# A change to a kernel

A Trainium2 kernel in raw Bass. Each change is traced through the code before it is run; then its result is given, and at the end why.

## The inputs

From the reference program:

~~~python
kernel_name = 'mk_gps_d4_gnn_r16_1f8160'
~~~

The reference program's inputs, by name, type and shape:

~~~text
x: float32 [3125, 256]
src: int32 [50000]
dst: int32 [50000]
edge_weight: float32 [50000]
L0_gnn_W: float32 [256, 256]
L0_gnn_att_src: float32 [4, 64]
L0_gnn_att_dst: float32 [4, 64]
L0_gnn_bias: float32 [256]
L0_gnn_gamma: float32 [256]
L0_gnn_beta: float32 [256]
L0_mix_w_qkv: float32 [256, 768]
L0_mix_b_qkv: float32 [768]
L0_mix_kln_g: float32 [32]
L0_mix_kln_b: float32 [32]
L0_mix_vln_g: float32 [32]
L0_mix_vln_b: float32 [32]
L0_mix_w1: float32 [256, 256]
L0_mix_b1: float32 [256]
L0_mix_w2: float32 [256, 256]
L0_mix_b2: float32 [256]
L0_ffn_gate_w: float32 [256, 8]
L0_ffn_gate_b: float32 [8]
L0_ffn_W1: float32 [8, 256, 512]
L0_ffn_b1: float32 [8, 512]
L0_ffn_W2: float32 [8, 512, 256]
L0_ffn_b2: float32 [8, 256]
L1_gnn_c1_w1: float32 [256, 256]
L1_gnn_c1_b1: float32 [256]
L1_gnn_c1_w2: float32 [256, 256]
L1_gnn_c1_b2: float32 [256]
L1_gnn_c1_g: float32 [256]
L1_gnn_c1_b: float32 [256]
L1_gnn_bn1_g: float32 [256]
L1_gnn_bn1_b: float32 [256]
L1_gnn_c2_w1: float32 [256, 256]
L1_gnn_c2_b1: float32 [256]
L1_gnn_c2_w2: float32 [256, 256]
L1_gnn_c2_b2: float32 [256]
L1_gnn_c2_g: float32 [256]
L1_gnn_c2_b: float32 [256]
L1_gnn_bn2_g: float32 [256]
L1_gnn_bn2_b: float32 [256]
L1_mix_W_qkv: float32 [256, 384]
L1_mix_W_out: float32 [128, 256]
L1_mix_b_out: float32 [256]
L1_ffn_Wg: float32 [256, 8]
L1_ffn_bg: float32 [8]
L1_ffn_bias: float32 [8]
L1_ffn_W1: float32 [8, 256, 512]
L1_ffn_b1: float32 [8, 512]
L1_ffn_W2: float32 [8, 512, 256]
L1_ffn_b2: float32 [8, 256]
L2_gnn_W: float32 [256, 256]
L2_gnn_att_src: float32 [8, 32]
L2_gnn_att_dst: float32 [8, 32]
L2_gnn_bias: float32 [256]
L2_gnn_gamma: float32 [256]
L2_gnn_beta: float32 [256]
L2_mix_W_qkv: float32 [256, 768]
L2_mix_b_qkv: float32 [768]
L2_mix_W_out: float32 [256, 256]
L2_mix_b_out: float32 [256]
L2_ffn_attention_mask: float32 [8, 1, 1, 256]
L2_ffn_wr: float32 [256, 1]
L2_ffn_br: float32 [1]
L2_ffn_w1: float32 [256, 1024]
L2_ffn_b1: float32 [1024]
L2_ffn_w2: float32 [1024, 256]
L2_ffn_b2: float32 [256]
L3_gnn_W1: float32 [256, 512]
L3_gnn_b1: float32 [512]
L3_gnn_W2: float32 [512, 512]
L3_gnn_b2: float32 [512]
L3_gnn_W3: float32 [512, 256]
L3_gnn_b3: float32 [256]
L3_mix_wq: float32 [256, 256]
L3_mix_wk: float32 [256, 256]
L3_mix_wv: float32 [256, 256]
L3_mix_wo: float32 [256, 256]
L3_mix_bo: float32 [256]
L3_mix_ln_k_g: float32 [64]
L3_mix_ln_k_b: float32 [64]
L3_mix_ln_v_g: float32 [64]
L3_mix_ln_v_b: float32 [64]
L3_ffn_Wr: float32 [256, 8]
L3_ffn_br: float32 [8]
L3_ffn_ln_g: float32 [8, 256]
L3_ffn_ln_b: float32 [8, 256]
L3_ffn_W1: float32 [8, 256, 1024]
L3_ffn_b1: float32 [8, 1024]
L3_ffn_W2: float32 [8, 1024, 256]
L3_ffn_b2: float32 [8, 256]
~~~

## The kernel

This version passes the check below. Parts that the changes do not touch are left out, as marked.

~~~python
import numpy as np
import concourse.bass as bass
from concourse import mybir
from contextlib import ExitStack
F32 = mybir.dt.float32
BF16 = mybir.dt.bfloat16
U16 = mybir.dt.uint16
I32 = mybir.dt.int32
ALU = mybir.AluOpType
ACT = mybir.ActivationFunctionType
AX = mybir.AxisListType.X
N, D, E = 3125, 256, 50000
# ... lines 13 to 26 left out
    def put(self, name, *key, by=1):
        v = self.value[name] = self.value.get(name, 0) + by
        assert v < 32000, name
        if key:
            self.steps[key] = (name, v)
        return self.sem(name), by
    def land(self, name, *key):
        return self.put(name, *key, by=16)
    def of(self, *key):
        name, v = self.steps.get(key, ("none", 1))
        return self.sem(name), v
# ... lines 38 to 50 left out
        before, self.held[i], self.where[key] = self.held[i], key, i
        return self.aps[i], before
    def of(self, *key):
        return self.aps[self.where.get(key, 0)]
# ... lines 55 to 65 left out
def rows(v, n):
    return v.rearrange("(t p) f -> p t f", p=n)
SPANS = ((0, 112), (112, P))
def program(nc, inp, out):
    ctx = ExitStack()
    book = Book(lambda name: ctx.enter_context(nc.semaphore(name)))
    put, land, of, last = book.put, book.land, book.of, book.last
    arena = ctx.enter_context(nc.sbuf_tensor("arena", [128, WORDS], F32))
# ... lines 74 to 105 left out
    XT = at(S0, 2, N, p=128)
# ... lines 107 to 125 left out
    XNT, SUM = dd("XNT", [N + 256, D + 8]), dd("SUM", [N + 256, D])
# ... lines 127 to 129 left out
    def consts_pool(e):
# ... lines 131 to 153 left out
        e.iota(nowhere.bitcast(I32), pattern=[[1, 1]], base=N + 1, channel_multiplier=1).then_inc(*put("const"))
# ... lines 155 to 164 left out
    def clear_sp(e):
        for v, d in ((XNT, 88), (SUM, 128)):
            dst = v[N:N + 256, :].rearrange("(a b) (c d) -> a (b c) d", b=2, d=d)
# ... lines 168 to 205 left out
    def turn_pe(e, g, src, ready, gate=None):
        for c, (n0, w) in enumerate(CH):
            for kk in range(2):
# ... lines 209 to 211 left out
                for i in range(w // P):
                    t = n0 // P + i
                    if kk == 0:
                        e.wait_ge(*of(*ready(t)))
# ... lines 216 to 311 left out
    def l0_keys_sp(e):
# ... lines 313 to 316 left out
        for v, name in zip(m0b, ("bk0", "bv0")):
            e.dma_start(v, vec_n(name)).then_inc(*land("mix_w"))
        for v, name in zip(m0prm, ("kln_g", "kln_b", "vln_g", "vln_b")):
# ... lines 320 to 332 left out
        for ps, before in pair:
# ... lines 334 to 346 left out
    def l0_keys_act(e):
        g = "m0"
        for u in range(len(UNITS) + 1):
            if u < len(UNITS):
                v, vv, tt, tv, s2, s3, gg, bb = unit0(u)
                e.wait_ge(*of(g, "centred", u))
                if u > 1:
                    e.wait_ge(*of(g, "summed", u - 2))
# ... lines 355 to 364 left out
    def l0_keys_dve(e):
# ... lines 366 to 383 left out
        def spread(u):
            v, vv, tt, tv, s2, s3, gg, bb = unit0(u)
            e.wait_ge(*of(g, "squared", u))
            e.tensor_reduce(s2, tv, AX, ALU.add).then_inc(*put("mix_v", g, "summed", u))
# ... lines 388 to 404 left out
        for k in range(2):
            e.scalar_tensor_tensor(out=m0kvs[:, k, :], in0=banks.of(g, "kvs", k)[:, 0:128], scalar=1.0 / N, in1=bmask32,
# ... lines 407 to 502 left out
    def l3_mix_sp(e):
        for i, name in ((1, "wkT"), (2, "wvT"), (0, "wqT")):
            e.dma_start(m3W[i], mat(inp[name])).then_inc(*land("mix_w"))
        for v, name in zip(m3prm, ("ln_k_g", "ln_k_b", "ln_v_g", "ln_v_b")):
# ... lines 507 to 564 left out
    def l3_mix_act(e):
        g = "m3"
        def squares(u):
            v, vv, tt, tv, s2, s3, gg, bb = unit3(u)
            for t in range(UNITS[u][0], UNITS[u][0] + 5):
                if u == t == 0:
                    e.wait_ge(*of("d3a", "u", T - 1))
# ... lines 572 to 574 left out
            if u > 1:
                e.wait_ge(*of(g, "summed", u - 2))
# ... lines 577 to 606 left out
    def l3_mix_dve(e):
        g = "m3"
        def spread(u):
# ... lines 610 to 612 left out
            e.tensor_reduce(s2, tv, AX, ALU.add).then_inc(*put("heads_v", g, "summed", u))
# ... lines 614 to 633 left out
        for k in range(2):
            yield U3 * len(UNITS) + 26 + k
            e.wait_ge(*of(g, "kvsum", k))
            e.scalar_tensor_tensor(out=m3kvs[:, k, :], in0=banks.of(g, "kvs", k)[:, 0:128], scalar=1.0 / N, in1=bmask64,
# ... lines 638 to 646 left out
    m1kT = at(S0 + 19050, N, p=128)
# ... lines 648 to 677 left out
        ps, before = banks.take(g, "ctx", **HIGH)
# ... lines 679 to 711 left out
    def l1_mix_act(e):
# ... lines 713 to 717 left out
        e.wait_ge(*of("c1a", "table"))
# ... lines 719 to 798 left out
    def l2_mix_pe(e):
        g, acc = "m2", {}
        def keys(b):
# ... lines 802 to 808 left out
            for j in range(5):
# ... lines 810 to 819 left out
                e.matmul(acc[2][0:1, 0:D], ones[0:P, 0:1], m2sq[t % 5], start=(t == 0), stop=(t == T - 1)).then_inc(
                    *put("mix_p", g, "summed", t))
# ... lines 822 to 874 left out
    def l2_mix_act(e):
        g = "m2"
        def keys(b):
            ts = range(5 * b, 5 * b + 5)
            for t in ts:
                yield c_kv(t) + 5
                e.wait_ge(*of(g + "v", "mm", t))
                if t > 9:
                    e.wait_ge(*of(g, "summed", t - 10))
# ... lines 884 to 890 left out
            for j, t in enumerate(ts):
# ... lines 892 to 897 left out
                if t > 4:
                    e.wait_ge(*of(g, "summed", t - 5))
# ... lines 900 to 942 left out
    def l2_mix_dve(e):
# ... lines 944 to 954 left out
        def keys(b):
            for t in range(5 * b, 5 * b + 5):
                yield c_kv(t) + 2
                e.wait_ge(*of(g + "k", "mm", t))
                if t > 9:
                    e.wait_ge(*of(g, "summed", t - 10))
# ... lines 961 to 981 left out
        def norms():
            c = c_kv(T - 1)
            yield c + 35
            e.wait_ge(*of(g, "summed", T - 1))
# ... lines 986 to 996 left out
            e.tensor_scalar(m2cn[:, 4:6], m2cn[:, 2:4], float(N) ** -0.5, None, ALU.mult).then_inc(*put("mix_v"))
# ... lines 998 to 1098 left out
    def gate_sp(e, m):
        e.dma_start(gateW, mat(inp[m.gate_w])).then_inc(*land("moe_w", m.g, "gate"))
        for v, name in zip(m.gb, m.biases):
            e.dma_start(v, vec_n(name)).then_inc(*land("moe_w", m.g, "loads"))
    def moe_sp(e, m):
        g = m.g
        def begin():
            for t0 in range(0, T, 5):
                for a, b in SPANS:
                    e.dma_start(rows(SUM[0:N, :], P)[a:b, t0:t0 + 5, :], X[a:b, t0:t0 + 5, :]).then_inc(
# ... lines 1109 to 1111 left out
        for t0 in range(0, T, 5):
# ... lines 1113 to 1115 left out
            for a, b in SPANS:
                e.dma_start(rows(XNT[0:N, :], P)[a:b, t0:t0 + 5, 0:D], XN[a:b, t0:t0 + 5, :]).then_inc(
                    *land("moe_t", g, "table"))
        e.wait_ge(*of(g, "cw"))
        for a, b in SPANS:
            e.dma_start(rows(XNT[0:N, :], P)[a:b, :, D:D + 8], m.cw[a:b]).then_inc(*land("moe_t", g, "table"))
# ... lines 1122 to 1124 left out
        def weights(k):
# ... lines 1126 to 1129 left out
            e.dma_start(m.W[i], inp[m.pre + "_pack"][bass.ds(v, 1), :, :].rearrange("o p f -> p (o f)")).then_inc(
# ... lines 1131 to 1133 left out
            e.dma_start(m.b2[i], inp[m.pre + "_b2"][bass.ds(v, 1), :].rearrange("o f -> (o f)").partition_broadcast(128)
# ... lines 1135 to 1137 left out
        e.wait_ge(*of(g, "summed", NT - 1))
        for i, t0 in enumerate(range(0, T, 5)):
# ... lines 1140 to 1144 left out
            else:
                for a, b in SPANS:
                    e.dma_start(X[a:b, t0:t0 + 5, :], rows(SUM[0:N, :], P)[a:b, t0:t0 + 5, :]).then_inc(
# ... lines 1148 to 1150 left out
    def moe_pool(e, m):
        g = m.g
        def fetch(k):
            if k < NT:
# ... lines 1155 to 1158 left out
                for j in range(2):
                    e.indirect_dma_start(out=m.XR[i][:, j, :], out_offset=None, in_=XNT[:, :],
                                         in_offset=bass.IndirectOffsetOnAxis(ap=m.ridi[:, 2 * k + j:2 * k + j + 1], axis=0)
                                         ).then_inc(*land("moe_x%d" % i, g, "x", k))
        e.wait_ge(*of(g, "table"))
        e.wait_ge(*of(g, "rows"))
# ... lines 1165 to 1167 left out
        for k in range(NT):
            fetch(k + 3)
            e.wait_ge(*of(g, "y", k))
            if k:
                e.wait_ge(*of(g, "summed", k - 1))
            for j in range(2):
                e.indirect_dma_start(out=SUM[:, :], out_offset=bass.IndirectOffsetOnAxis(
                    ap=m.ridi[:, 2 * k + j:2 * k + j + 1], axis=0), in_=m.Y[k % 2][:, j, :], in_offset=None,
                    compute_op=ALU.add).then_inc(*land("moe_add", g, "summed", k))
# ... lines 1177 to 1185 left out
        ps, before = banks.take(g, "rows_")
# ... lines 1187 to 1268 left out
    def moe_dve(e, m):
# ... lines 1270 to 1297 left out
        e.tensor_copy(m.R.rearrange("p t e -> p (t e)"), banks.of(g, "R")[0:P, 0:200]).then_inc(*put("moe_v", g, "R"))
# ... lines 1299 to 1340 left out
        settle(e, e.tensor_scalar(m.rid[:, 0:NT], second, float(N), 128.0, ALU.is_ge, ALU.mult), "moe_v")
        settle(e, e.tensor_tensor(second, second, m.rid[:, 0:NT], ALU.add), "moe_v")
        settle(e, e.tensor_copy(m.ridi, m.rno), "moe_v", g, "rows")
        book.steps[g, "rows_"] = book.steps[g, "rows"]
# ... lines 1345 to 1363 left out
        def results(k):
# ... lines 1365 to 1367 left out
            if k > 1:
                e.wait_ge(*of(g, "summed", k - 2))
# ... lines 1370 to 1384 left out
    f2row, f2jk = at(F2 + 543, N), at(F2 + 3668, N)
# ... lines 1386 to 1396 left out
    def l2_ffn_sp(e):
# ... lines 1398 to 1400 left out
        e.dma_start(f2row, row_of(0, 0, N).partition_broadcast(P)).then_inc(*land("row", "f2", "row"))
# ... lines 1402 to 1404 left out
        ps, before = banks.take(g, "wT")
# ... lines 1406 to 1439 left out
    def l2_ffn_dve(e):
# ... lines 1441 to 1450 left out
        for ci, (n0, w) in enumerate(CH):
            t0, t1 = n0 // P, (n0 + w) // P
            for t in range(t0, t1):
# ... lines 1454 to 1459 left out
                e.tensor_scalar(f2jk[:, lo:N], f2row[:, lo:N], sc, None, ALU.is_gt, ALU.add,
# ... lines 1461 to 1477 left out
    KC = 416
    NB, PB = 400, 40
    ROWS = KC // 4
    eidx, edl, ew = at(Q0, KC, p=128, dt=I32), at(Q0 + 416, KC, p=128), at(Q0 + 832, KC, p=128)
# ... lines 1482 to 1510 left out
    pPAD = at(p0 + 31640, KC, 6, p=128)
# ... lines 1512 to 1519 left out
    def prep_pool(e):
# ... lines 1521 to 1529 left out
        for x in pX:
            e.wait_ge(*last("prep_g"))
            e.memset(x[96:128, :, 0:2 * T], 0.0).then_inc(*put("prep_g", "p", "blank"))
        for b in range(NB):
# ... lines 1534 to 1539 left out
            e.indirect_dma_start(out=REC[:, :], out_offset=bass.IndirectOffsetOnAxis(ap=ADR[:, b:b + 1], axis=0),
                                 in_=VAL[:, b, :], in_offset=None).then_inc(*land("sort%d" % (b % 8), "p", "moved", b))
        for i in range(8):
            e.wait_ge(*of("p", "moved", NB - 1 - i))
    def edges_sp(e):
# ... lines 1545 to 1548 left out
        for a, b in SPANS:
            e.dma_start(X[a:b], rows(inp["x"], P)[a:b]).then_inc(*land("x", "x"))
    def prep_sp(e):
        e.wait_ge(*of("p", "pad"))
        e.dma_start(REC[0:128 * KC, :].rearrange("(p k) c -> p (k c)", p=128), pPAD.rearrange("p k c -> p (k c)")).then_inc(
            *land("prep_pad", "p", "padded"))
        e.wait_ge(*of("p", "one"))
        e.dma_start(LIFT[2].rearrange("(q r) c -> r q c", r=100), pONES).then_inc(*land("prep_rows", "p", "rows"))
        for i, dsts in enumerate(((LROW,), (LIFT[1], LIFT[3]), (LIFT[0], LIFT[4]))):
            e.wait_ge(*of("p", "rowout", i))
            for dst in dsts:
                e.dma_start(dst.rearrange("(q r) c -> r q c", r=100), pROW[i]).then_inc(*land("prep_rows", "p", "rows"))
        e.wait_ge(*of("p", "rows"))
        e.wait_ge(*of("p", "blank"))
# ... lines 1563 to 1590 left out
        all_, before = banks.take("p", "count", lo=7, hi=8)
# ... lines 1592 to 1600 left out
                e.wait_ge(*of(*before))
            e.wait_ge(*of("p", "sl", c))
            for j in range(20):
                ins = e.matmul(ps[0:P, j * T:(j + 1) * T], pSL[c % 2][:, j, :], pST[:, c * 20 + j, :], start=True, stop=True)
            ins.then_inc(*put("prep_p", "p", "histmm", c))
            if c:
                count(c - 1)
        count(NB // 20 - 1)
        e.wait_ge(*of("p", "count"))
        for key, lhs in (("tot", ones[0:P, :]), ("up", upper)):
            ps, before = banks.take("p", key, lo=0, hi=7)
            if before:
                e.wait_ge(*of(*before))
            e.matmul(ps[0:lhs.shape[1], 0:T], lhs, ncnt, start=True, stop=True).then_inc(*put("prep_p", "p", key + "mm"))
        for n in range(NB // 2):
            i, r = n // 20, n % 20
            if r == 0:
                e.wait_ge(*of("p", "lifted", i))
                e.wait_ge(*of("p", "lo", i))
            if n > 7:
                e.wait_ge(*of("p", "pairs", n - 8))
            for j in range(2):
                b = 2 * r + j
                ins = e.matmul(banks.aps[n % 8][0:P, 175 * j:175 * j + 175], pZ[i % 2][:, b, :], pX[i % 2][:, b, :],
                               start=True, stop=True)
            ins.then_inc(*put("prep_p", "p", "pairsmm", n))
    def prep_act(e):
        for i in range(3):
            e.wait_ge(*of("p", "rowmm", i))
            e.activation(pROW[i].rearrange("p q c -> p (q c)"), banks.of("p", "rowout", i)[0:100, 0:500], ACT.Copy).then_inc(
                *put("prep_s", "p", "rowout", i))
        e.activation(pIDB, ident[0:P, 0:P], ACT.Copy).then_inc(*put("prep_s"))
        for c in range(NB // 20):
            e.wait_ge(*of("p", "histmm", c))
            if c > 1:
                e.wait_ge(*of("p", "countmm", c - 2))
            h = banks.of("p", "hist", c)[0:P, 0:500]
            e.activation(pHC[c % 2], h, ACT.Copy).then_inc(*put("prep_s", "p", "small", c))
            e.activation(pHB[c // 2][:, :, 1 + c % 2 * 20:21 + c % 2 * 20], h.rearrange("p (j t) -> p t j", t=T), ACT.Copy).then_inc(
                *put("prep_s", "p", "hist", c))
        e.wait_ge(*of("p", "deg"))
        e.activation(ndinv, ndinv, ACT.Sqrt).then_inc(*put("prep_s", "p", "root"))
        e.wait_ge(*of("p", "blank"))
        for i in range(NB // PB):
            e.wait_ge(*of("p", "scan", i))
            if i > 1:
                e.wait_ge(*of("p", "pairsmm", 20 * i - 21))
            e.activation(pX[i % 2][0:P, :, 0:T], pHB[i][:, :, 0:PB].rearrange("p t b -> p b t"), ACT.Copy
                         ).then_inc(*put("prep_s", "p", "hi", i))
    def prep_dve(e):
        for v in (iotaL, iotaP):
            e.wait_ge(*of("p", "iotas"))
            settle(e, e.tensor_copy(v, v.bitcast(I32)), "prep_v")
        e.tensor_copy(etid, etidi).then_inc(*put("prep_v"))
        e.memset(pPAD, 0.0).then_inc(*put("prep_v"))
        e.memset(VAL, 0.0).then_inc(*put("prep_v"))
        e.memset(pRANK, 0.0).then_inc(*put("prep_v"))
# ... lines 1658 to 1663 stand in the diff
        for c, src in ((5, pDI), (2, pW), (0, pSI)):
            ins = e.tensor_copy(VAL[0:P, :, c], src)
            ins.then_inc(*put("prep_v"))
        e.wait_ge(*last("prep_v"))
        def split(val, t, l, key):
            settle(e, e.tensor_scalar(t, val, 0.008, -0.496, ALU.mult, ALU.add), "prep_v")
            settle(e, e.tensor_scalar(t, t, MAGIC, None, ALU.add), "prep_v")
            settle(e, e.tensor_scalar(t, t, MAGIC, None, ALU.subtract), "prep_v")
            settle(e, e.scalar_tensor_tensor(out=l, in0=t, scalar=-125.0, in1=val, op0=ALU.mult, op1=ALU.add), "prep_v",
                   "p", key)
        split(VAL[0:P, :, 5], pT, pL, "tl")
        settle(e, e.tensor_scalar(pCT, pT, -12.0, None, ALU.add), "prep_v")
        settle(e, e.scalar_tensor_tensor(out=pNS, in0=pCT, scalar=-0.5, in1=pCT, op0=ALU.mult, op1=ALU.mult),
               "prep_v", "p", "lifts")
        e.tensor_tensor(pST, bcast(iotaL[0:P, 0:T], NB), bcast(pT, T, 2), ALU.is_equal).then_inc(*put("prep_v", "p", "st"))
        for c in range(NB // 20):
            if c > 1:
                e.wait_ge(*of("p", "histmm", c - 2))
            elif c == 0:
                e.wait_ge(*of("p", "padded"))
            e.tensor_tensor(pSL[c % 2], bcast(iotaL[0:P, :], 20), bcast(pL[:, c * 20:(c + 1) * 20], P, 2),
                            ALU.is_equal).then_inc(*put("prep_v", "p", "sl", c))
        split(VAL[0:P, :, 0], VAL[0:P, :, 4], VAL[0:P, :, 3], "sltl")
        e.tensor_copy(VAL[0:P, :, 1], pL).then_inc(*put("prep_v"))
        e.wait_ge(*of("p", "rowmm", 2))
        e.memset(pSLOT, 0.0).then_inc(*put("prep_v"))
        def onehot(j):
            i, r = j // 2, j % 2
            if i < NB // PB:
                e.wait_ge(*of("p", "piece", j))
                if i > 1:
                    e.wait_ge(*of("p", "pairsmm", 20 * i - 21))
                bs = slice(20 * r, 20 * r + 20)
                e.tensor_scalar(pX[i % 2][0:P, bs, 2 * T:], pLR[r], iotaP[0:P, :], None, ALU.is_equal).then_inc(*put("prep_v"))
                e.tensor_scalar(pZ[i % 2][0:P, bs, :], pLR[r], iotaP[0:P, :], None, ALU.is_equal).then_inc(
                    *put("prep_v", "p", "onehot", j))
        def scan(i):
            if i < NB // PB:
                v = pHB[i].rearrange("p t b -> p (t b)")
                settle(e, e.tensor_copy(pHB[i][:, :, 0], pHB[i - 1][:, :, PB] if i else pBASE[0:P, :]), "prep_v")
                settle(e, e.tensor_tensor_scan(v, pS0.rearrange("p t b -> p (t b)"), v, 0.0, ALU.mult, ALU.add), "prep_v",
                       "p", "scan", i)
        def low(i):
            if i < NB // PB:
                x = pX[i % 2]
                e.wait_ge(*of("p", "hi", i))
                e.tensor_tensor(x[0:P, :, T:2 * T], pHB[i][:, :, 0:PB].rearrange("p t b -> p b t"),
                                x[0:P, :, 0:T], ALU.subtract).then_inc(*put("prep_v", "p", "lo", i))
        e.wait_ge(*of("p", "hist", NB // 20 - 1))
        e.wait_ge(*of("p", "countmm", NB // 20 - 1))
        settle(e, e.tensor_reduce(ncnt, banks.of("p", "count")[0:P, 0:500].rearrange("p (j t) -> p t j", t=T), AX, ALU.add),
               "prep_v", "p", "count")
        e.tensor_scalar(nempty, ncnt, 0.0, None, ALU.is_equal).then_inc(*put("prep_v"))
        e.tensor_scalar(ndinv, ncnt, 1.0, None, ALU.add).then_inc(*put("prep_v", "p", "deg"))
        e.wait_ge(*of("p", "totmm"))
        settle(e, e.tensor_scalar(pNCH, banks.of("p", "tot")[:, 0:T], 1.0 / 128, 127.0 / 256, ALU.mult, ALU.add), "prep_v",
               "p", "tot")
        settle(e, e.tensor_scalar(pNCH, pNCH, MAGIC, None, ALU.add), "prep_v")
        settle(e, e.tensor_scalar(pNCH, pNCH, MAGIC, None, ALU.subtract), "prep_v")
        settle(e, e.tensor_tensor_scan(pCS, ones[:, 0:T], pNCH, 0.0, ALU.mult, ALU.add), "prep_v")
        e.wait_ge(*of("p", "upmm"))
        settle(e, e.tensor_copy(pUP[0:P, :], banks.of("p", "up")[0:P, 0:T]), "prep_v", "p", "up")
        settle(e, e.tensor_tensor(pTOT, pCS, pNCH, ALU.subtract), "prep_v")
# ... lines 1727 to 1755 left out
                settle(e, e.tensor_tensor(s, s, pRANK[:, bs], ALU.add), "prep_v")
                settle(e, e.tensor_scalar(c1, s, 1.0 / 128, -127.0 / 256, ALU.mult, ALU.add), "prep_v")
                settle(e, e.tensor_scalar(c1, c1, MAGIC, None, ALU.add), "prep_v")
                settle(e, e.tensor_scalar(c1, c1, MAGIC, None, ALU.subtract), "prep_v")
                settle(e, e.scalar_tensor_tensor(out=s, in0=c1, scalar=-128.0, in1=s, op0=ALU.mult, op1=ALU.add), "prep_v")
                settle(e, e.scalar_tensor_tensor(out=s, in0=s, scalar=float(KC), in1=c1, op0=ALU.mult, op1=ALU.add), "prep_v")
                settle(e, e.tensor_copy(ADR[0:P, bs], s), "prep_v", "p", "address", n // 10)
        e.wait_ge(*of("p", "root"))
        e.reciprocal(ndinv, ndinv).then_inc(*put("prep_v"))
        settle(e, e.tensor_copy(pSLOT_K, etid), "prep_v")
        settle(e, e.tensor_scalar(etid, pSLOT_K, pCS[:, 0:1], None, ALU.is_ge), "prep_v")
# ... lines 1767 to 1769 left out
        settle(e, e.tensor_scalar(eTK, etid[0:T, :], iotaP[0:T, :], None, ALU.is_equal), "prep_v", "p", "tiles")
# ... lines 1771 to 1777 left out
    def order_sp(e):
# ... lines 1779 to 1790 left out
        for i, dst in enumerate((SLR, STR, DLR)):
            e.wait_ge(*of("o", "row", i))
            e.dma_start(dst, rROW[i]).then_inc(*land("order_r", "o", "rows"))
        e.wait_ge(*of("o", "rows"))
# ... lines 1795 to 1813 left out
        ps, before = banks.take("o", "rb")
# ... lines 1815 to 1820 left out
        ins.then_inc(*put("order_p", "o", "rbmm"))
        e.wait_ge(*of("o", "ends"))
        ps, before = banks.take("o", "ends2")
        if before:
            e.wait_ge(*of(*before))
        for i in range(4):
            ins = e.matmul(ps[0:8, i * ROWS:(i + 1) * ROWS], rB[i], ident[0:ROWS, 0:ROWS] if i < 2 else J104, start=True,
                           stop=True)
        ins.then_inc(*put("order_p", "o", "endsmm"))
    def order_act(e):
        for i in range(3):
            e.wait_ge(*of("o", "rowmm", i))
            e.activation(rROW[i], banks.of("o", "row", i)[0:ROWS, :], ACT.Copy).then_inc(*put("order_s", "o", "row", i))
    def order_dve(e):
        e.memset(rEDGE[:, 0:1], -7.0).then_inc(*put("order_v"))
        e.memset(rEDGE[:, 1:2], -9.0).then_inc(*put("order_v", "o", "edge"))
        e.wait_ge(*of("o", "rec"))
        e.tensor_copy(eidx, rREC[:, :, 0]).then_inc(*put("order_v"))
        e.tensor_copy(edl, rREC[:, :, 1]).then_inc(*put("order_v"))
        e.tensor_copy(ew, rREC[:, :, 2]).then_inc(*put("order_v"))
        e.wait_ge(*of("o", "rowmm", 3))
        e.tensor_copy(rDST, banks.of("o", "row", 3)[0:ROWS, :]).then_inc(*put("order_v", "o", "row", 3))
        e.wait_ge(*of("o", "near"))
        e.wait_ge(*last("order_v"))
        e.tensor_tensor(rPREV, rDST, rPREV, ALU.not_equal).then_inc(*put("order_v", "o", "firstrow"))
        e.tensor_tensor(rNEXT, rDST, rNEXT, ALU.not_equal).then_inc(*put("order_v", "o", "nebrow"))
        e.wait_ge(*last("order_v"))
        e.tensor_scalar(sRf, rPREV, -BIG, None, ALU.mult).then_inc(*put("order_v"))
        for key, dst in (("first", efirst), ("neb", rNEb)):
            e.wait_ge(*of("o", key + "mm"))
            e.tensor_copy(dst.rearrange("p (r g) -> p g r", g=4), banks.of("o", key)[:, 0:KC].rearrange(
                "p (g r) -> p g r", g=4)).then_inc(*put("order_v", "o", key))
        e.wait_ge(*of("o", "rbmm"))
        settle(e, e.tensor_scalar(sRb, banks.of("o", "rb")[0:ROWS, :], -BIG, None, ALU.mult), "order_v", "o", "rb")
        for i, src in enumerate((sRf, sRb)):
            e.tensor_copy(rB[2 * i], src[:, 0:1].broadcast_to([ROWS, 8])).then_inc(*put("order_v"))
            settle(e, e.tensor_reduce(rB[2 * i + 1][:, 0:1], src, AX, ALU.min), "order_v")
            settle(e, e.tensor_copy(rB[2 * i + 1][:, 1:8], rB[2 * i + 1][:, 0:1].broadcast_to([ROWS, 7])), "order_v", "o",
                   "ends")
        e.memset(sRf[:, 0:1], -BIG).then_inc(*put("order_v"))
        e.memset(sRb[:, 0:1], -BIG).then_inc(*put("order_v"))
        e.wait_ge(*of("o", "endsmm"))
        for i in range(4):
            e.tensor_copy(sB[i], banks.of("o", "ends2")[0:8, i * ROWS:(i + 1) * ROWS]).then_inc(
                *put("order_v", "o", "ends2"))
    RING, SRING = 6, 4
    PASSES = []
    class Pass:
        def __init__(self, g, table, width, acc, ring, weight=None, factor=None, extra=None):
            self.g, self.table, self.width, self.acc0 = g, table, width, acc
            self.weight, self.factor, self.extra = weight, factor, extra
            self.heads = 0 if factor is None else factor.shape[1]
            self.full = width + self.heads
            self.G = [at(ring + i * self.full, self.full, p=128) for i in range(RING)]
            self.S = [at(ring + RING * self.full + i * P, P, p=128) for i in range(SRING)]
            self.acc = at(acc, T, self.full)
            self.end = ring + RING * self.full + SRING * P
    def pass_begin_dve(e, m):
# ... lines 1879 to 1891 stand in the diff
        for k in range(KC):
            upto(k)
            ps, before = banks.take(m.g, "added", k, **(room or {}))
            if before:
                e.wait_ge(*of(*before))
            e.wait_ge(*of(m.g, "onehot", k))
            if m.heads:
                e.wait_ge(*of(m.g, "extra", k))
                e.wait_ge(*of(m.g, "weighed", k))
            else:
                e.wait_ge(*of(m.g, "rows", k))
            e.matmul(ps[0:P, 0:m.full], m.S[k % SRING], m.G[k % RING], start=True, stop=True).then_inc(
                *put("pass_p", m.g, "summed", k))
        upto(9 * KC)
    def pass_act(e, m, steps=None):
        upto = beside(steps)
        for k in range(KC):
            upto(k)
            if k >= RING:
                e.wait_ge(*of(m.g, "summed", k - RING))
            e.activation(m.G[k % RING][:, m.width:m.full], m.extra[:, :, k], ACT.Copy).then_inc(
                *put("pass_s", m.g, "extra", k))
        upto(9 * KC)
    def pass_dve(e, m, steps=None):
        upto = beside(steps)
        offs = []
        def onehot(k):
            if k < KC:
                if k >= SRING:
                    e.wait_ge(*of(m.g, "summed", k - SRING))
                if m.weight is None:
                    ins = e.tensor_scalar(m.S[k % SRING], iotaL, edl[:, k:k + 1], None, ALU.is_equal)
                else:
                    ins = e.tensor_scalar(m.S[k % SRING], iotaL, edl[:, k:k + 1], m.weight[:, k:k + 1], ALU.is_equal,
                                          ALU.mult)
                ins.then_inc(*put("pass_v", m.g, "onehot", k))
        def weigh(k):
            c = m.width // m.heads
            v = m.G[k % RING][:, 0:m.width].rearrange("p (h c) -> p h c", c=c)
            e.wait_ge(*of(m.g, "rows", k))
            e.tensor_tensor(v, v, bcast(m.factor[:, :, k], c, 2), ALU.mult).then_inc(*put("pass_v", m.g, "weighed", k))
        def add(k):
            if k % 16 == 0:
                offs[:] = [0] * 16 if e is count else nc.values_load_multi_w_load_instructions(
                    etidi[0:1, k:k + 16], engines=(mybir.EngineType.DVE,), min_val=0, max_val=(T - 1) * m.full,
                    skip_runtime_bounds_check_because="a tile's number, 0 to 24, times the width of a tile")[1]
            o = arena[0:P, bass.ds(offs[k % 16] + m.acc0, m.full)]
            e.wait_ge(*of(m.g, "summed", k))
            if k:
                e.wait_ge(*of(m.g, "added", k - 1))
            e.tensor_tensor(o, banks.of(m.g, "added", k)[0:P, 0:m.full], o, ALU.add).then_inc(*put("pass_v", m.g, "added", k))
        e.wait_ge(*last("pass_v"))
        onehot(0)
        onehot(1)
        lag = 2 if m.heads else 1
        for k in range(KC + lag):
            upto(k)
# ... lines 1949 to 1955 left out
    class Gat:
        def __init__(self, g, pre, H, C, eps, w0):
            self.g, self.pre, self.H, self.C, self.eps = g, pre, H, C, eps
            self.table = dd("TAB" + g, [N, H * (C + 1)])
# ... lines 1960 to 1992 left out
            self.run = Pass(g, self.table, H * (C + 1), B, 6400, factor=self.ex, extra=self.fm)
# ... lines 1994 to 1997 left out
    def source_loads_sp(e, a):
        e.dma_start(a.W[:, :, 0:D], mat(inp[a.pre + "_W"])).then_inc(*land("gat_w"))
        for v, name in zip(a.att, ("_att_src", "_att_dst")):
            e.dma_start(v, inp[a.pre + name].rearrange("a b -> (a b)").partition_broadcast(128)).then_inc(
                *land("gat_w", a.g, "loads"))
    def source_sp(e, a):
        e.wait_ge(*of(a.g, "ones"))
        for t0 in range(0, T, 5):
            e.wait_ge(*of(a.g, "out", t0 + 4))
            e.wait_ge(*of(a.g, "out", t0 + 3))
            for p, q in SPANS:
                e.dma_start(rows(a.table, P)[p:q, t0:t0 + 5, :], a.h1[p:q, t0:t0 + 5].rearrange("p t h c -> p t (h c)")
                            ).then_inc(*land("gat_t", a.g, "table"))
# ... lines 2011 to 2039 left out
    def logits_sp(e, a):
        for i in range(KC // 16):
            if i > 2:
                e.wait_ge(*of(a.g, "looked", i - 3))
            if i == 2:
                e.wait_ge(*of(a.g, "table"))
                for x in (1, 2):
                    e.wait_ge(*of(a.g, "adx", 6 * a.H - x))
            for j, src in enumerate((SLR, DLR, STR)):
                if j == 2:
                    e.wait_ge(*of(a.g, "blank", i % 3))
# ... lines 2051 to 2141 left out
    def logits_dve(e, a):
# ... lines 2143 to 2151 left out
        for n in range(3):
            if n == 2:
                e.wait_ge(*of(a.g, "table"))
            e.memset(a.pieces[n][2], 0.0).then_inc(*put("logit_v", a.g, "blank", n))
# ... lines 2156 to 2162 left out
        e.wait_ge(*of(a.g, "table"))
# ... lines 2164 to 2210 left out
        ps, before = banks.take(a.g, "in", 2)
# ... lines 2212 to 2245 left out
    def largest_dve(e, a):
        H, marks = a.H, (sRf, sRb)
        for v, r in zip(a.open, marks):
# ... lines 2249 to 2293 left out
    def rows_sp(e, a, free=None):
# ... lines 2295 to 2298 left out
        e.wait_ge(*of(a.g, "table"))
        for t0 in range(0, T, 5):
            for p, q in SPANS:
                e.dma_start(a.h1[p:q, t0:t0 + 5].rearrange("p t h c -> p t (h c)"), rows(a.table, P)[p:q, t0:t0 + 5, :]
# ... lines 2303 to 2337 left out
                o = a.out[:, t, :].rearrange("p (h c) -> p h c", c=C)
                e.tensor_tensor(o, a.h1[:, t, :, 0:C], bcast(exs[:, t, :], C, 2), ALU.mult).then_inc(*put("join_v"))
            e.wait_ge(*last("join_v"))
            for t in range(T):
                o = a.out[:, t, :].rearrange("p (h c) -> p h c", c=C)
                e.tensor_tensor(o, o, v[:, t, :, 0:C], ALU.add).then_inc(*put("join_v"))
            e.wait_ge(*last("join_v"))
            for t in range(T):
                o = a.out[:, t, :].rearrange("p (h c) -> p h c", c=C)
                e.tensor_tensor(o, o, bcast(den[:, t, :], C, 2), ALU.mult).then_inc(*put("join_v"))
            e.wait_ge(*last("join_v"))
            for t in range(T):
                e.tensor_tensor(a.out[:, t, :], a.out[:, t, :], a.bi, ALU.add).then_inc(*put("join_v", a.g, "biased", t))
        norm_tiles_dve(e, a.g + "n", a.out, a.out, by=lambda t: (a.g, "biased", t))
        for t0 in range(0, T, 5):
            v, xv = a.out[:, t0:t0 + 5, :], X[:, t0:t0 + 5, :]
            for t in range(t0, t0 + 5):
                e.wait_ge(*of(a.g + "n", "tile", t))
            settle(e, e.tensor_tensor(v, v, bcast(a.ga, 5), ALU.mult), "join_v")
            e.tensor_tensor(xv, xv, v, ALU.add).then_inc(*put("join_v", a.g, "joined", t0 // 5))
    pIDB2 = at(6400, 126, dt=BF16)
    TAB = dd("TAB", [N, D])
    c1h = at(S0 + 6250, T, D)
    c1acc0 = S0 + 12650
    c1acc = at(c1acc0, T, D)
    c1h2 = at(S0 + 19050, 2, N, p=128)
    C1 = S0 + 25300
    c1w = [at(C1 + 512 * i, 2, D, p=128) for i in range(4)]
    c1bias = [at(C1 + 2048 + 256 * i, D) for i in range(2)]
    C1NAMES = ("c1_b2", "c1_g", "c1_b", "bn1_g", "bn1_b", "c2_b2", "c2_g", "c2_b", "bn2_g", "bn2_b")
    c1p = {name: at(C1 + 2560 + 2 * i, 2, p=128) for i, name in enumerate(C1NAMES)}
    C1B = C1 + 2580
    bns, bnm = at(C1B, 2 * len(CH), 6, p=128), at(C1B + 300, 2, 2, p=128)
    bnsc, bnsh, bntm = (at(C1B + 304 + 2 * i, 2, p=128) for i in range(3))
    c1ag = [at(C1B + 312 + i * 1000, 2, 500, p=128) for i in range(2)]
    c1pass = {g: Pass(g, TAB, D, c1acc0, C1B + 2312, weight=ew) for g in ("c1a", "c1b")}
    assert c1pass["c1a"].end <= Q0, c1pass["c1a"].end
    def table_sp(e, g, table, src, done):
        for t0 in range(0, T, 5):
            for t in range(t0, t0 + 5):
                e.wait_ge(*of(*done(t)))
            for a, b in SPANS:
                e.dma_start(rows(table, P)[a:b, t0:t0 + 5, :], src[a:b, t0:t0 + 5, :]).then_inc(*land("table", g, "table"))
    def l1_first_sp(e):
        e.dma_start(c1w[0], mat(inp["L1_gnn_c1_w1"])).then_inc(*land("conv_f"))
        e.dma_start(c1bias[0], vec_n("L1_gnn_c1_b1")).then_inc(*land("conv_f", "c1a", "weights"))
    def l1_gnn_sp(e):
        l1_mix_sp(e)
        for v, name in zip(c1w[1:], ("c1_w2", "c2_w1", "c2_w2")):
            e.dma_start(v, mat(inp["L1_gnn_" + name])).then_inc(*land("conv_w"))
        e.dma_start(c1bias[1], vec_n("L1_gnn_c2_b1")).then_inc(*land("conv_w"))
        for name in C1NAMES:
            vec_t(e, c1p[name], inp["L1_gnn_" + name]).then_inc(*land("conv_w", "c1", "loads"))
        for g in ("c1a", "c1b"):
            table_sp(e, g, TAB, c1h, lambda t: (g, "relu", t))
    def l1_gnn_pool(e):
        for g in ("c1a", "c1b"):
            if g == "c1b":
                e.wait_ge(*of("c1a", "turn", len(CH) - 1, 1))
            e.memset(c1acc, 0.0).then_inc(*put("conv_g", g, "zero"))
            pass_pool(e, c1pass[g], (g, "table"))
    def conv_pe(e, g, src, wa, wb, bias, ready=None, steps=None):
        e.wait_ge(*of(*(("c1", "loads") if ready else (g, "weights"))))
        for ci, (n0, w) in enumerate(CH):
            if ready:
                for k in range(2):
                    e.wait_ge(*of(ready, "done", k, ci))
            lin_n_pe(e, g, src, 2, wa, D, range(n0 // P, (n0 + w) // P), bias=bias[0:1, :], sem="conv_p")
        pass_pe(e, c1pass[g], steps, LOW if steps else None)
        e.wait_ge(*of("c1", "loads"))
        e.wait_ge(*of(g, "added", KC - 1))
        for ci, (n0, w) in enumerate(CH):
            i = ci % 2
            for kk in range(2):
                ps, before = banks.take(g, "turned", ci, kk)
                if before:
                    e.wait_ge(*of(*before))
                for j in range(w // P):
                    ins = e.transpose(ps[:, j * P:(j + 1) * P], c1acc[:, n0 // P + j, kk * 128:(kk + 1) * 128],
                                      ident[0:P, 0:P])
                ins.then_inc(*put("conv_p", g, "turn", ci, kk))
            for oo in range(2):
                ps, before = banks.take(g, "second", ci, oo)
                if before:
                    e.wait_ge(*of(*before))
                for kk in range(2):
                    if oo == 0:
                        e.wait_ge(*of(g, "turned", ci, kk))
                    ins = e.matmul(ps[:, 0:w], wb[:, kk, oo * 128:(oo + 1) * 128], c1ag[i][:, kk, 0:w], start=(kk == 0),
                                   stop=(kk == 1))
                ins.then_inc(*put("conv_p", g, "secondmm", ci, oo))
    def conv_dve(e, g, ba, steps=None):
        e.wait_ge(*of(*(("c1a", "weights") if steps else ("c1", "loads"))))
        for t in range(0, T, 2):
            e.wait_ge(*of(g, "mm", t))
            settle(e, e.tensor_tensor(c1h[:, t, :], banks.of(g, "out", t)[0:P, 0:D], ba, ALU.add), "conv_v", g, "out", t)
            e.tensor_scalar(c1h[:, t, :], c1h[:, t, :], 0.0, None, ALU.max).then_inc(*put("conv_v", g, "relu", t))
        e.wait_ge(*of(g, "zero"))
        pass_dve(e, c1pass[g], steps)
        e.wait_ge(*of("c1", "loads"))
        for ci, (n0, w) in enumerate(CH):
            e.wait_ge(*of(g, "turn", ci, 0))
            if ci > 1:
                e.wait_ge(*of(g, "secondmm", ci - 2, 1))
            e.tensor_copy(c1ag[ci % 2][:, 0, 0:w], banks.of(g, "turned", ci, 0)[:, 0:w]).then_inc(
                *put("conv_v", g, "turned", ci, 0))
            if ci:
                stats_dve(e, g, ci - 1)
        stats_dve(e, g, len(CH) - 1)
    def conv_act(e, g, bb):
        for t in range(1, T, 2):
            e.wait_ge(*of(g, "mm", t))
            e.activation(c1h[:, t, :], banks.of(g, "out", t)[0:P, 0:D], ACT.Relu).then_inc(*put("conv_s", g, "relu", t))
            book.steps[g, "out", t] = book.steps[g, "relu", t]
        if g == "c1a":
            l1_mix_act(e)
        for ci, (n0, w) in enumerate(CH):
            e.wait_ge(*of(g, "turn", ci, 1))
            if ci > 1:
                e.wait_ge(*of(g, "secondmm", ci - 2, 1))
            e.activation(c1ag[ci % 2][:, 1, 0:w], banks.of(g, "turned", ci, 1)[:, 0:w], ACT.Copy).then_inc(
# ... lines 2459 to 2516 left out
    def l1_gnn_pe(e):
        conv_pe(e, "c1a", XT, c1w[0], c1w[1], c1bias[0], steps=[l1_mix_pe(e)])
        conv_pe(e, "c1b", c1h2, c1w[2], c1w[3], c1bias[1], "bn1b")
# ... lines 2520 to 2523 left out
                if before:
                    e.wait_ge(*of(*before))
                for kk in range(2):
                    if t == n0 // P:
                        e.wait_ge(*of("c1", "resid", kk, ci))
                    ins = e.transpose(ps[0:P, kk * 128:(kk + 1) * 128], c1h2[:, kk, t * P:(t + 1) * P], ident[:, :])
                ins.then_inc(*put("conv_p", "c1", "mm", t))
    def l1_gnn_dve(e):
        settle(e, e.tensor_scalar(etidi, etid, float(D), None, ALU.mult), "conv_v")
        conv_dve(e, "c1a", c1bias[0], [l1_mix_dve(e)])
        coef_dve(e, "bn1a", c1p["c1_g"], c1p["c1_b"])
        stats_again_dve(e, "bn1a")
        coef_dve(e, "bn1b", c1p["bn1_g"], c1p["bn1_b"])
        chunks_dve(e, "bn1b")
        conv_dve(e, "c1b", c1bias[1])
        coef_dve(e, "bn1c", c1p["c2_g"], c1p["c2_b"])
        stats_again_dve(e, "bn1c")
        coef_dve(e, "bn1d", c1p["bn2_g"], c1p["bn2_b"])
        for ci, (n0, w) in enumerate(CH):
            for k in range(2):
                v = c1h2[:, k, n0:n0 + w]
                e.scalar_tensor_tensor(out=v, in0=v, scalar=bnsc[:, k:k + 1], in1=XT[:, k, n0:n0 + w], op0=ALU.mult,
                                       op1=ALU.add).then_inc(*put("conv_v", "c1", "plus", k, ci))
        for t in range(T):
            add_x_dve(e, "c1", t, "conv_v")
    def l1_gnn_act(e):
        conv_act(e, "c1a", c1p["c1_b2"])
        pieces_act(e, "bn1a")
        chunks_act(e, "bn1b")
        conv_act(e, "c1b", c1p["c2_b2"])
        pieces_act(e, "bn1c")
        coef_act(e, "bn1d")
        for ci, (n0, w) in enumerate(CH):
            for k in range(2):
                v = c1h2[:, k, n0:n0 + w]
                e.wait_ge(*of("c1", "plus", k, ci))
                e.activation(v, v, ACT.Relu, bias=bnsh[:, k:k + 1]).then_inc(*put("conv_s", "c1", "resid", k, ci))
    TAB2 = dd("TAB2", [N, 512])
    d3hT = at(XN0, 4, N, p=128)
    d3acc0 = S0 + 6250
    d3acc, d3acc2 = at(d3acc0, T, D), at(d3acc0, T, 512)
    D3 = d3acc0 + 12800
    d3W1, d3W2, d3W3 = at(D3, 2, 512, p=128), at(D3 + 1024, 4, 512, p=128), at(D3 + 3072, 4, D, p=128)
    d3b1, d3b2, d3b3 = at(D3 + 4096, 4, p=128), at(D3 + 4100, 4, p=128), at(D3 + 4104, D)
    d3ag = [at(D3 + 4360 + i * 1000, 2, 500, p=128) for i in range(2)]
    d3R = D3 + 6360
    d3pass = [Pass("d3a", TAB, D, d3acc0, d3R), Pass("d3c", TAB2, 512, d3acc0, d3R), Pass("d3e", TAB, D, d3acc0, d3R)]
    assert d3pass[1].end <= Q0
    def l3_gnn_sp(e):
        l3_mix_sp(e)
        vec_t(e, d3b1, inp["L3_gnn_b1"]).then_inc(*land("deg_w"))
        vec_t(e, d3b2, inp["L3_gnn_b2"]).then_inc(*land("deg_w"))
        e.dma_start(d3b3, vec_n("L3_gnn_b3")).then_inc(*land("deg_w"))
        e.dma_start(d3W1, mat(inp["L3_gnn_W1"])).then_inc(*land("deg_w", "d3", "loads"))
        e.wait_ge(*of("m3", "mm", T - 1))
        for v, name in ((d3W2, "W2"), (d3W3, "W3")):
            e.dma_start(v, mat(inp["L3_gnn_" + name])).then_inc(*land("deg_l", "d3", "later"))
        table_sp(e, "d3c", TAB2, d3acc2, lambda t: ("d3c", "out", t))
        table_sp(e, "d3e", TAB, d3acc, lambda t: ("d3e", "out", t))
    def l3_gnn_pool(e):
        for m in d3pass:
            pass_pool(e, m, (m.g, "table"))
    def scaled_act(e, g, dst, f):
        for t in range(1, T, 2):
            e.wait_ge(*of(g, "mm", t))
            e.activation(dst[:, t, :], banks.of(g, "out", t)[0:P, 0:f], ACT.Copy, scale=ndinv[:, t:t + 1]).then_inc(
                *put("deg_s", g, "out", t))
    def scaled_dve(e, g, dst, f):
        for t in range(0, T, 2):
            e.wait_ge(*of(g, "mm", t))
            e.tensor_scalar(dst[:, t, :], banks.of(g, "out", t)[0:P, 0:f], ndinv[:, t:t + 1], None, ALU.mult).then_inc(
                *put("deg_v", g, "out", t))
    def l3_gnn_pe(e):
        pass_pe(e, d3pass[0], [l3_mix_pe(e)], LOW)
        e.wait_ge(*of("d3", "loads"))
        for ci, (n0, w) in enumerate(CH):
            for kk in range(2):
                ps, before = banks.take("d3a", "turned", ci, kk)
                if before:
                    e.wait_ge(*of(*before))
                for j in range(w // P):
                    t = n0 // P + j
                    if kk == 0:
                        e.wait_ge(*of("d3a", "scaled", t))
                    ins = e.transpose(ps[:, j * P:(j + 1) * P], d3acc[:, t, kk * 128:(kk + 1) * 128], ident[0:P, 0:P])
                ins.then_inc(*put("deg_p", "d3a", "turn", ci, kk))
            for oo in range(4):
                ps, before = banks.take("d3a", "t", ci, oo)
                if before:
                    e.wait_ge(*of(*before))
                for kk in range(2):
                    if oo == 0:
                        e.wait_ge(*of("d3a", "turned", ci, kk))
                    ins = e.matmul(ps[:, 0:w], d3W1[:, kk, oo * 128:(oo + 1) * 128], d3ag[ci % 2][:, kk, 0:w],
                                   start=(kk == 0), stop=(kk == 1))
                ins.then_inc(*put("deg_p", "d3a", "tmm", ci, oo))
        e.wait_ge(*of("d3", "later"))
        e.wait_ge(*of("d3a", "t", len(CH) - 1, 3))
        lin_n_pe(e, "d3c", d3hT, 4, d3W2, 512, range(T), sem="deg_p")
        pass_pe(e, d3pass[1])
        for ci, (n0, w) in enumerate(CH):
            for kk in range(4):
                ps, before = banks.take("d3c", "h", ci, kk)
                if before:
                    e.wait_ge(*of(*before))
                for j in range(w // P):
                    t = n0 // P + j
                    if kk == 0:
                        e.wait_ge(*of("d3c", "scaled", t))
                    ins = e.transpose(ps[:, j * P:(j + 1) * P], d3acc2[:, t, kk * 128:(kk + 1) * 128], ident[0:P, 0:P])
                ins.then_inc(*put("deg_p", "d3c", "turn", ci, kk))
        e.wait_ge(*of("d3c", "h", len(CH) - 1, 3))
        lin_n_pe(e, "d3e", d3hT, 4, d3W3, D, range(T), sem="deg_p")
        pass_pe(e, d3pass[2])
    def l3_gnn_act(e):
        l3_mix_act(e)
        for ci, (n0, w) in enumerate(CH):
            e.wait_ge(*of("d3a", "turn", ci, 1))
            if ci > 1:
                e.wait_ge(*of("d3a", "tmm", ci - 2, 3))
            e.activation(d3ag[ci % 2][:, 1, 0:w], banks.of("d3a", "turned", ci, 1)[:, 0:w], ACT.Copy).then_inc(
                *put("deg_s", "d3a", "turned", ci, 1))
            for oo in range(4):
                e.wait_ge(*of("d3a", "tmm", ci, oo))
                e.activation(d3hT[:, oo, n0:n0 + w], banks.of("d3a", "t", ci, oo)[:, 0:w], ACT.Tanh,
                             bias=d3b1[:, oo:oo + 1]).then_inc(*put("deg_s", "d3a", "t", ci, oo))
        scaled_act(e, "d3c", d3acc2, 512)
        for ci, (n0, w) in enumerate(CH):
            for kk in range(4):
                e.wait_ge(*of("d3c", "turn", ci, kk))
                e.activation(d3hT[:, kk, n0:n0 + w], banks.of("d3c", "h", ci, kk)[:, 0:w], ACT.Tanh,
                             bias=d3b2[:, kk:kk + 1]).then_inc(*put("deg_s", "d3c", "h", ci, kk))
        scaled_act(e, "d3e", d3acc, D)
    def l3_rows_dve(e):
        for t in range(T):
            e.wait_ge(*of("n3", "tile", t))
            e.tensor_scalar(d3acc[:, t, :], XN[:, t, :], ndinv[:, t:t + 1], None, ALU.mult).then_inc(
                *put("deg_v", "d3a", "u", t))
    def l3_gnn_dve(e):
        settle(e, e.tensor_scalar(etidi, etid, float(D), None, ALU.mult), "deg_v")
        l3_weights_dve(e)
        e.wait_ge(*of("d3a", "table"))
        pass_dve(e, d3pass[0], [l3_mix_dve(e)])
        for t in range(T):
            e.tensor_scalar(d3acc[:, t, :], d3acc[:, t, :], ndinv[:, t:t + 1], None, ALU.mult).then_inc(
                *put("deg_v", "d3a", "scaled", t))
        for ci, (n0, w) in enumerate(CH):
            e.wait_ge(*of("d3a", "turn", ci, 0))
            if ci > 1:
                e.wait_ge(*of("d3a", "tmm", ci - 2, 3))
            e.tensor_copy(d3ag[ci % 2][:, 0, 0:w], banks.of("d3a", "turned", ci, 0)[:, 0:w]).then_inc(
                *put("deg_v", "d3a", "turned", ci, 0))
        settle(e, e.tensor_scalar(etidi, etid, 512.0, None, ALU.mult), "deg_v")
        scaled_dve(e, "d3c", d3acc2, 512)
        e.wait_ge(*of("d3c", "table"))
        for t in range(1, T, 2):
            e.wait_ge(*of("d3c", "out", t))
        pass_dve(e, d3pass[1])
        for t in range(T):
            e.tensor_scalar(d3acc2[:, t, :], d3acc2[:, t, :], ndinv[:, t:t + 1], None, ALU.mult).then_inc(
                *put("deg_v", "d3c", "scaled", t))
        settle(e, e.tensor_scalar(etidi, etid, float(D), None, ALU.mult), "deg_v")
        scaled_dve(e, "d3e", d3acc, D)
        e.wait_ge(*of("d3e", "table"))
        pass_dve(e, d3pass[2])
# ... lines 2689 to 2864 left out
    def gpsimd_program(e):
# ... lines 2866 to 2871 left out
        pass_pool(e, gats[0].run, (gats[0].g, "table"))
# ... lines 2873 to 2882 left out
        pass_pool(e, gats[1].run, (gats[1].g, "table"))
# ... lines 2884 to 2889 left out
    def sync_program(e):
# ... lines 2891 to 2928 left out
        table_sp(e, "d3a", TAB, d3acc, lambda t: ("d3a", "u", t))
# ... lines 2930 to 2960 left out
def _layout(inputs):
# ... lines 2962 to 2978 left out
    for pre, hid in (("L0_ffn", 512), ("L1_ffn", 512), ("L3_ffn", 1024)):
# ... lines 2980 to 2985 left out
        arrays[pre + "_pack"] = np.ascontiguousarray(np.concatenate(parts, axis=2))
    return arrays
def kernel(**inputs):
# ... lines 2989 to 2994 left out
    out = nc.dram_tensor("out", (N, D), F32, kind="ExternalOutput").ap()
# ... lines 2996 to 2998 left out
~~~

## The check

Each version is built for the chip and then run in the instruction-level simulator with its race detector on. The run must end, and the outputs must be finite and agree with the reference within bounds. A version can fail by a data race, a semaphore race, a deadlock, NaN or inf, wrong values, a read of memory that it has not written, or a refusal by the build. The simulator fills memory that was never written with NaN and refuses most reads of bytes that still belong to an earlier tile.

## Change 1, to the kernel above

~~~diff
--- before.py
+++ after.py
@@ -1658,6 +1658,7 @@
         e.memset(pS0, 1.0).then_inc(*put("prep_v"))
         e.wait_ge(*last("prep_v"))
         e.memset(pS0[:, :, 0], 0.0).then_inc(*put("prep_v"))
+        e.memset(pPAD[:, :, 0], 1048576.0).then_inc(*put("prep_v"))
         e.memset(pPAD[:, :, 1], -1.0).then_inc(*put("prep_v"))
         e.memset(pPAD[:, :, 5], -1.0).then_inc(*put("prep_v", "p", "pad"))
         e.wait_ge(*of("p", "edges"))
@@ -1879,13 +1880,17 @@
         e.memset(m.acc, 0.0).then_inc(*put("pass_v"))
         e.tensor_scalar(etidi, etid, float(m.full), None, ALU.mult).then_inc(*put("pass_v"))
     def pass_pool(e, m, ready=None):
+        for v in m.G:
+            e.memset(v[:, 0:m.width], 0.0).then_inc(*put("pass_m", m.g, "blank"))
         if ready:
             e.wait_ge(*of(*ready))
+        e.wait_ge(*of(m.g, "blank"))
         for k in range(KC):
             if k >= RING:
                 e.wait_ge(*of(m.g, "summed", k - RING))
             e.indirect_dma_start(out=m.G[k % RING][:, 0:m.width], out_offset=None, in_=m.table[:, :],
-                                 in_offset=bass.IndirectOffsetOnAxis(ap=eidx[:, k:k + 1], axis=0)).then_inc(
+                                 in_offset=bass.IndirectOffsetOnAxis(ap=eidx[:, k:k + 1], axis=0), bounds_check=N - 1,
+                                 oob_is_err=False).then_inc(
                 *land("pass_g%d" % (k % RING), m.g, "rows", k))
     def pass_pe(e, m, steps=None, room=None):
         upto = beside(steps)
~~~

### Trace

1. The diff in order.
 - Hunk 1, `prep_dve`: column 0 of `pPAD`, the source index of padding records, becomes 1048576.0 instead of 0. Semaphore `prep_v` gets one more increment.
 - Hunk 2, `pass_pool`: six memsets over `m.G[0..5][:, 0:m.width]` on Pool, on a new semaphore `pass_m` under key `(m.g, "blank")`. They stand ahead of `e.wait_ge(*of(*ready))`, and a wait on `blank` follows that one.
 - Hunk 2, the gather: `bounds_check=N - 1` (3124) and `oob_is_err=False` are added, so lanes holding 1048576 are skipped.

2. Does the new `pPAD` memset race with the full clear? `e.memset(pPAD, 0.0)` precedes `e.wait_ge(*last("prep_v"))`, and the new line follows that wait. Columns 0, 1 and 5 are disjoint. The step `("p", "pad")` is recorded at the last of the three, so its value counts the new increment, and `prep_sp` waits on it. That wait closes the question.

3. Is 1048576 carried intact? It is 2^20, exact in fp32. `e.tensor_copy(eidx, rREC[:, :, 0])` converts it to int32, below 2^24, where the Trainium skill (VectorE) calls integer operands exact. Real edges overwrite their own REC rows. The other users of column 0 lie partly in lines left out.

4. What does a skipped lane leave in G? On trips k = 0 to 5 it leaves the blank 0.0; from k = 6 it leaves the finite row of trip k - 6. Padding has `edl` = -1, so `is_equal` against `iotaL` gives a zero row in S, and the product adds 0. In the GAT pass `weigh` would multiply the old row again by `factor`; the values of `factor` on padding are in lines left out.

5. Semaphore `pass_m`: only Pool increments it. The first pass to run ends at 6, the next at 12, and each wait uses the latest recorded value. `wait_ge(blank)` orders a pass's own gathers behind its memsets, on all Q7 cores. Memset into SBUF is an ordinary Pool operation. No wait here can be met by a different increment.

6. Who last used the bytes of G when the memsets run? For `c1b` the code has `e.wait_ge(*of("c1a", "turn", len(CH) - 1, 1))` first. `conv_pe` reaches that turn only after `wait_ge(*of(g, "added", KC - 1))`, so every sum of c1a is finished. That pair is ordered.

7. For the degree layers, `l3_gnn_pool` is just `for m in d3pass: pass_pool(e, m, (m.g, "table"))`. All three passes use ring base `d3R`. Pass d3a has width 256: G covers words d3R+0 to d3R+1536, and its four S buffers cover d3R+1536 to d3R+2036. Pass d3c has width 512: G[0] covers 0 to 512, G[1] to 1024, G[2] to 1536, G[3] 1536 to 2048. So d3c's G[0..2] overlays all of d3a's G, and G[3] overlays d3a's S.

8. Walk Pool at the end of d3a. Trip k = 415 waits for `("d3a", "summed", 409)`, then issues the gather into G[415 % 6] = G[1], words 256 to 512. The loop ends. The next instruction on Pool is d3c's memset of G[0], words 0 to 512. Is anything in between? No: the wait on `("d3c", "table")` now stands after the memsets, and `blank` concerns the memsets themselves.

9. What is outstanding then? Gathers 410 to 415 are bounded only by summed 404 to 409. Issuing a gather on Pool is not its completion; the Trainium skill (DMA) gives the completion semaphore as the ordering available, and Pool waits on no `rows` of those trips. PE still has to read G for k = 410 to 415 and S for 412 to 415, while DVE's `onehot` may still be writing S. Nothing orders these with the Pool memsets. The same boundary recurs from d3c to d3e.

10. Did another line cover it before? The `table` wait did: `table_sp` for d3c waits for `("d3c", "out", t)`, which depends on the whole d3a pass being summed and scaled. That order still protects the gathers, not the memsets.

11. First entries into gats, c1a and d3a also blank ahead of `ready`; their earlier occupants and waits are in lines left out, so nothing is concluded there.

12. Weighing: the unordered overlap at d3a to d3c exists on every schedule, a Pool memset against in-flight DMA writes and PE reads of the same SBUF words. Lost rows could also give wrong sums, but the race detector meets the conflicting accesses first. Hunk 1 and the semaphore look sound. A data race is forecast.

Verdict before the run: it fails with a data race (chance of passing: 4 in 100).

### Result

The version failed with a data race.

~~~text
RaceCondition: Single-core race (core 0)
WRITE(arena) without proper synchronization with prior op WRITE(arena) that updates pass_g0 to 5600, but this WRITE only waited on pass_g0 >= 5584. The prior op is SDMA packets on SWDGE queue 0 (qPoolDynamic) engines 0,1,2,3,4,5,6,7,8,9,10,11,12,13,14,15 (#2734 on engine 0).
Prior Instruction I-92220 :  PL DMACopy out=[dt.float32@arena_set+38210:[[51200, 128], [1, 256]]] in=[dt.float32@TAB_set:[[256, 3125], [1, 256]], dt.int32@arena_set+45614:[[51200, 128], [1, 1]], R[Pool_val_3124_92218]] queue=qPoolDynamic mode=Copy oob_is_err=False cce_op=AluOpType.bypass single_packet=False ant_dge_precooked=False  update:S[pass_g0]+=16
Current Instruction I-92225 :  PL Memset out=[dt.float32@arena_set+38210:[[51200, 128], [1, 512]]] mode=Const constant=0  update:S[pass_m]++1
~~~

## Trying a fix

Steps 8 to 10 found this. `pass_g0` reaches 5600 with d3a's trip 414, the fifth pass of 70 such increments; Pool knew only 5584, trip 408. The 512-wide Memset is d3c's `G[0]`. Moving the memsets behind `ready` restores the order, at d3e too.

~~~diff
--- before.py
+++ after.py
@@ -1881,8 +1881,8 @@
         e.tensor_scalar(etidi, etid, float(m.full), None, ALU.mult).then_inc(*put("pass_v"))
     def pass_pool(e, m, ready=None):
+        if ready:
+            e.wait_ge(*of(*ready))
         for v in m.G:
             e.memset(v[:, 0:m.width], 0.0).then_inc(*put("pass_m", m.g, "blank"))
-        if ready:
-            e.wait_ge(*of(*ready))
         e.wait_ge(*of(m.g, "blank"))
         for k in range(KC):
~~~

The `table` wait follows the earlier pass's sums, and those follow its gathers, so the memsets gain the order that the gathers already had. `blank` still holds the gathers back, and no new wait or count appears. The remaining risk is in values: GAT's `weigh` multiplies a stale row by a likely finite factor, and the skip of index 1048576 has yet to be proved on 512-wide rows. A pass is likely. Chance of passing: 88 in 100.

The patched version passed the check.

The run confirms that the moved memsets close the race and that blanking, index 1048576 and the skips pass on this input. The patched version was not run on a chip. This cures the fault and keeps the whole change; it gives up blanking while the table is awaited. `pass_pool` is shared, so every pass gets the moved order. That d3a is "the fifth pass" rests partly on left-out lines of `gpsimd_program`; the widths 256 and 512 bear it out.

## Why change 1 failed

A write to a reused ring needs the previous user's gathers landed and its reads finished. Before the change, the `table` wait protected the bytes, because d3c's table depends on all of d3a.

A chip could give wrong sums too (not run): the Trainium skill's DMA page gives the completion semaphore as what shows that a gather's data has landed, and a memset can zero rows PE has not yet read.

The trace in hindsight. The forecast was right. Steps 7 to 9 decided it, and they hold. Step 8 followed k = 415 into G[1]; the message names the write at G[0]'s start, by count k = 414, which the same 512-word memset also covers. Step 9's "S for 412 to 415" is a partial list, since 410 and 411 may be unread as well. The result confirms the d3a to d3c boundary; the pass of the patched version settles the simulator's view of `pPAD` and of the skipped lanes. Step 4's "row of trip k - 6" holds only for a lane that trip k - 6 fetched; where that trip skipped the lane too, an older row or the blank stays. Steps 3, 4 and 11 left points to omitted lines.

To carry over. When new writes to a ring buffer are placed ahead of an existing wait, check whether that wait was also what kept the previous user's last DMA gathers and reads off those bytes, above all where consecutive passes share a base address; their widths need not differ.
